# A change to a kernel

A Trainium2 kernel in Tile for eight cores. Each change is traced through the code before it is run; then its result is given, and at the end why.

## The inputs

From the reference program:

~~~python
kernel_name = 'mk_xattn_seq_d1_seqx_r2_40f633'
~~~

The reference program's inputs, by name, type and shape, before any split over the cores:

~~~text
x: bfloat16 [2, 2048, 640]
ctx_2048: bfloat16 [2, 154, 1024]
fside_S_0: bfloat16 [2048]
L0_xattn_W_q: bfloat16 [640, 640]
L0_xattn_W_k: bfloat16 [1024, 640]
L0_xattn_W_v: bfloat16 [1024, 640]
L0_xattn_W_k_ip: bfloat16 [1024, 640]
L0_xattn_W_v_ip: bfloat16 [1024, 640]
L0_xattn_W_out: bfloat16 [640, 640]
L0_xattn_b_out: bfloat16 [640]
~~~

## The kernel

This version passes the check below.

~~~python
from concourse import mybir
import concourse.bass as bass
from concourse.libnrt import PhysicalAddress, get_dma_mask_from_physical, logical_to_physical_core_id
F32 = mybir.dt.float32
BF = mybir.dt.bfloat16
AF = mybir.ActivationFunctionType
ALU = mybir.AluOpType
AX = mybir.AxisListType
ET = mybir.EngineType
EPS2 = 1e-24
LNS = 2.0 ** 20
SCALE = 32 ** -0.5
ZMIN, ZMAX = 1e-6, 1e15
RNMAX = (EPS2 * LNS) ** -0.5
GROUPS = [list(range(8))]
QUARTER = ("core_b", "hbm")
def input_shard_spec():
    return {
        "x": ("core_a", QUARTER, None),
        "ctx_2048": ("core_a", None, None),
        "fside_S_0": (QUARTER,),
        "L0_xattn_W_k": (None, QUARTER),
        "L0_xattn_W_v": (None, QUARTER),
        "L0_xattn_W_k_ip": (None, QUARTER),
        "L0_xattn_W_v_ip": (None, QUARTER),
    }
def _phys(arm, rank):
    base = arm.logical - arm.logical % 8
    return logical_to_physical_core_id(base + rank, arm.node_id_4, trn_type="TRN2")
def kernel(tc, ins, outs):
    nc = tc.nc
    out = outs[0]
    x = ins["x"].rearrange("b s c -> (b s) c").rearrange("(p k) c -> p k c", k=4)
    ctx = ins["ctx_2048"].rearrange("b t e -> (b t) e")
    out_t = out.rearrange("b s c -> (b s) c").rearrange("(r p k) c -> p r k c", p=128, k=4)
    with (
        tc.sbuf_pool(name="const", bufs=1) as cp,
        tc.sbuf_pool(name="work", bufs=2) as wp,
        tc.sbuf_pool(name="prod", bufs=8) as ep,
        tc.sbuf_pool(name="exact", bufs=1) as fp,
        tc.psum_pool(name="psc", bufs=2) as psc,
        tc.psum_pool(name="pgm", bufs=2) as pgm,
        tc.psum_pool(name="pgl", bufs=1) as pgl,
        tc.psum_pool(name="pvz", bufs=1) as pvz,
        tc.psum_pool(name="pmi", bufs=1) as pmi,
        tc.manual_schedule(engines={ET.PE, ET.Activation, ET.DVE, ET.Pool, ET.SP}),
    ):
        def ct(shape, dt, name):
            return cp.tile(shape, dt, name=name)
        V, A, T, P = nc.vector, nc.scalar, nc.tensor, nc.gpsimd
        ctxm = ct([128, 1024], BF, "ctxm")
        ctxl = ct([26, 1024], BF, "ctxl")
        wk, wv, wki, wvi = (ct([128, 8, 160], BF, n) for n in ("wk", "wv", "wki", "wvi"))
        wq = ct([128, 5, 640], BF, "wq")
        wout = ct([128, 5, 640], BF, "wout")
        xs = ct([128, 4, 640], BF, "xs")
        mask = ct([128, 4], BF, "mask")
        nc.sync.dma_start(out=ctxm[:], in_=ctx[0:128, :])
        nc.scalar.dma_start(out=ctxl[:], in_=ctx[128:154, :])
        for t, n in ((wk, "L0_xattn_W_k"), (wv, "L0_xattn_W_v"), (wki, "L0_xattn_W_k_ip"), (wvi, "L0_xattn_W_v_ip")):
            nc.sync.dma_start(out=t[:], in_=ins[n].rearrange("(p k) c -> p k c", k=8))
        nc.sync.dma_start(out=xs[:], in_=x)
        wq_t = ins["L0_xattn_W_q"].rearrange("(p k) c -> p k c", k=5)
        nc.sync.dma_start(out=wq[:, :, 0:256], in_=wq_t[:, :, 0:256])
        nc.sync.dma_start(out=wq[:, :, 256:640], in_=wq_t[:, :, 256:640])
        nc.sync.dma_start(out=mask[:], in_=ins["fside_S_0"].rearrange("(p k) -> p k", k=4))
        warm = ct([128, 512], BF, "warm")
        V.memset(warm[:], 0.0)
        ident = ct([128, 128], BF, "ident")
        P.memset(ident[:], 0.0)
        P.affine_select(out=ident[:], in_=ident[:], compare_op=ALU.not_equal, fill=1.0,
                        base=0, pattern=[[-1, 128]], channel_multiplier=1)
        ones = ct([128, 1], BF, "ones")
        kbd = ct([128, 5, 128], BF, "kbd")
        kip = ct([128, 5, 16], BF, "kip")
        vipt = ct([128, 480], BF, "vipt")
        gbd = ct([128, 128], BF, "gbd")
        bdv = ct([128, 5, 148], BF, "bdv")
        g2ml = ct([128, 32], BF, "g2ml")
        bdone = ct([128, 4], BF, "bdone")
        vmm = ct([128, 20, 37], BF, "vmm")
        V.memset(ones[:], 1.0)
        ipn = ct([68, 160], BF, "ipn")
        esel = ct([68, 8], BF, "esel")
        V.tensor_copy(esel[:, 0:4], ident[0:68, 64:68])
        V.tensor_copy(esel[:, 4:8], ident[0:68, 32:36])
        for t in (kbd, kip, vipt, gbd, g2ml, bdone, ipn):
            V.memset(t[:], 0.0)
        zsel = ct([128, 4], BF, "zsel")
        V.tensor_copy(zsel[:], ident[:, 22:128:32])
        for j in range(4):
            V.memset(bdone[32 * j:32 * j + 22, j:j + 1], 1.0)
            V.memset(gbd[32 * j:32 * j + 22, 32 * j + 22:32 * j + 23], 1.0)
        V.memset(g2ml[:, 22:23], 1.0)
        P.memset(bdv[:], 0.0)
        P.memset(vmm[:, :, 36:37], 1.0)
        for j in range(4):
            P.memset(bdv[32 * j:32 * j + 22, :, 37 * j + 36:37 * j + 37], 1.0)
        A.preload_act_table_set("natural_log_exp_and_others")
        pw = psc.tile([128, 512], F32, name="sc")
        for _ in range(8):
            T.matmul(pw[:], lhsT=warm[:, 0:128], rhs=warm[:], start=True, stop=True)
        junk = ct([26, 1024], BF, "junk")
        ssq = ct([26, 1], F32, "ssq")
        A.activation(junk[:], ctxl[:], AF.Square, accum_out=ssq[:])
        V.tensor_scalar(ssq[:], ssq[:], EPS2, None, ALU.max)
        rip = ct([26, 1], F32, "rip")
        A.activation(rip[:], ssq[:], AF.Ln, scale=LNS)
        A.activation(rip[:], rip[:], AF.Exp, scale=-0.5)
        rsel = ct([26, 4], BF, "rsel")
        V.tensor_scalar(rsel[:], ident[0:26, 22:26], rip[:], LNS ** 0.5, ALU.mult, ALU.mult)
        one26 = ct([26, 128], BF, "one26")
        V.memset(one26[:], 1.0)
        sel = ct([22, 4, 32], BF, "sel")
        V.memset(sel[:], 0.0)
        V.tensor_copy(sel[:, :, 0:22], ident[0:22, 0:22].unsqueeze(1).to_broadcast([22, 4, 22]))
        ctxT = ct([128, 8, 154], BF, "ctxT")
        for hf in range(4):
            pt = (psc if hf % 2 else pgm).tile([128, 2, 154], BF, name="sc" if hf % 2 else "gm")
            for k2 in range(2):
                k = hf * 2 + k2
                T.transpose(pt[:, k2, 0:128], ctxm[:, k::8], ident[:])
                T.transpose(pt[:, k2, 128:154], ctxl[:, k::8], ident[0:26, 0:26])
            (A.copy if hf in (1, 2) else V.tensor_copy)(ctxT[:, 2 * hf:2 * hf + 2, :], pt[:])
        kA = ct([128, 158], BF, "kA")
        kB = ct([32, 158], BF, "kB")
        vms = ct([128, 160], BF, "vms")
        vls = ct([22, 160], BF, "vls")
        pk = pvz.tile([128, 158], F32, name="vza")
        for k in range(8):
            T.matmul(pk[:, 0:150], lhsT=wk[:, k, 0:128], rhs=ctxT[:, k, 0:150], start=k == 0, stop=k == 7)
        pv = psc.tile([128, 160], F32, name="sc")
        for k in range(8):
            T.matmul(pv[:], lhsT=ctxT[:, k, 0:128], rhs=wv[:, k, :], start=k == 0, stop=k == 7)
        A.copy(vms[:], pv[:])
        p4 = pvz.tile([128, 160], F32, name="vzb")
        for k in range(8):
            for c0, w, lhsT, rhs in ((0, 22, ctxT[:, k, 128:150], wv[:, k, :]), (32, 4, ctxT[:, k, 150:154], wvi[:, k, :]),
                                     (64, 4, ctxT[:, k, 150:154], wki[:, k, :]), (96, 32, wk[:, k, 128:160], ctxT[:, k, 0:150])):
                T.matmul(p4[c0:c0 + w, 0:rhs.shape[-1]], lhsT=lhsT, rhs=rhs, start=k == 0, stop=k == 7, skip_group_check=True,
                         tile_position=(0, c0))
        V.tensor_copy(ipn[64:68, :], p4[64:68, :])
        V.tensor_copy(ipn[32:36, :], p4[32:36, :])
        V.tensor_copy(vls[:], p4[0:22, :])
        V.tensor_copy(kB[:, 0:150], p4[96:128, 0:150])
        pgx = pgm.tile([22, 26], F32, name="gm")
        for k in range(8):
            T.matmul(pgx[:], lhsT=ctxT[:, k, 128:150], rhs=ctxT[:, k, 128:154], start=k == 0, stop=k == 7)
        prip = pmi.tile([128, 4], F32, name="mi")
        T.matmul(prip[:], lhsT=one26[:], rhs=rsel[:], start=True, stop=True)
        pg = pgm.tile([128, 154], F32, name="gm")
        for k in range(8):
            T.matmul(pg[:], lhsT=ctxT[:, k, 0:128], rhs=ctxT[:, k, 0:154], start=k == 0, stop=k == 7)
        pi = pgl.tile([32, 8], F32, name="gl")
        T.matmul(pk[:, 150:158], lhsT=ipn[:, 0:128], rhs=esel[:], start=True, stop=True)
        T.matmul(pi[:], lhsT=ipn[:, 128:160], rhs=esel[:], start=True, stop=True)
        V.tensor_copy(kA[:], pk[:])
        V.tensor_copy(kB[:, 150:158], pi[:])
        kT = ct([128, 5, 158], BF, "kT")
        vm4 = ct([128, 640], BF, "vm4")
        vl4 = ct([22, 640], BF, "vl4")
        recv = [ct([128, 8, 640], BF, f"recv{i}") for i in range(4)]
        mine = [ct([128, 640], BF, f"mine{i}") for i in range(4)]
        with tc.collective(replica_groups=GROUPS, shared_outs=[kT[:], vm4[:], vl4[:], *[r[:] for r in recv]], sems=7) as cc:
            for arm in tc.SwitchCoreId([ET.Pool]):
                r = arm.logical % 8
                b, q = r // 4, r % 4
                me = _phys(arm, r)
                taken = 0
                transfers = []
                for q2 in range(4):
                    to = _phys(arm, b * 4 + q2)
                    pa = PhysicalAddress.from_phys(to, node_id=arm.node_id_4)
                    free = get_dma_mask_from_physical(me, to) & ~taken
                    es = [e for e in range(16) if free >> e & 1][:4]
                    assert len(es) == 4
                    m = sum(1 << e for e in es)
                    taken |= m
                    def D(ap):
                        return bass.Dst(ap, rid=pa.rid, pnc=pa.pnc, write_sem=cc.sems[4].sem)
                    pieces = [([vms[:]], [D(vm4[:, 160 * q:160 * q + 160])]),
                              ([vls[:]], [D(vl4[:, 160 * q:160 * q + 160])])]
                    for n in range(5):
                        g, j = divmod(5 * q + n, 4)
                        src = kA[32 * n:32 * n + 32, :] if n < 4 else kB[:]
                        pieces.append(([src], [D(kT[32 * j:32 * j + 32, g, :])]))
                    transfers.append(bass.RemoteDMATransfer(dma_engine_mask=m, pieces=pieces))
                cc.remote_dma_fused(transfers)
            P.memset(wout[0:1, 0, 0:1], 0.0)
            nc.sync.dma_start(out=wout[:], in_=ins["L0_xattn_W_out"].rearrange("(g p) c -> p g c", g=5))
            us = ct([81, 640], BF, "us")
            nc.sync.dma_start(out=us[80:81, :], in_=ins["L0_xattn_b_out"][:].unsqueeze(0))
            cc.wait_inc(cc.sems[4], 16, acquire=[kT[:], vm4[:], vl4[:]])
            xT = ct([128, 5, 512], BF, "xT")
            def xtr(k):
                pool, name = ((psc, "sc"), (psc, "sc"), (pvz, "vza"), (pvz, "vzb"), (pmi, "mi"))[k]
                pt = pool.tile([128, 512], BF, name=name)
                for st in range(4):
                    T.transpose(pt[:, st * 128:(st + 1) * 128], xs[:, st, k::5], ident[:])
                (V.tensor_copy if k % 2 == 0 else A.copy)(xT[:, k, :], pt[:])
            xtr(0)
            gls = ct([22, 26], BF, "gls")
            V.tensor_copy(gls[:], pgx[:])
            xtr(1)
            ripb = ct([128, 4], F32, "ripb")
            V.tensor_copy(ripb[:], prip[:])
            xtr(2)
            gmm = ct([128, 128], BF, "gmm")
            V.tensor_scalar(g2ml[:, 0:22], pg[:, 128:150], 2.0, None, ALU.mult)
            V.tensor_copy(gmm[:], pg[:, 0:128])
            V.tensor_tensor(vmm[:, :, 32:36], pg[:, 150:154].unsqueeze(1).to_broadcast([128, 20, 4]), ripb[:].unsqueeze(1).to_broadcast([128, 20, 4]), ALU.mult)
            xtr(3)
            pr = pgl.tile([128, 26], F32, name="gl")
            T.matmul(pr[:], lhsT=sel[:].rearrange("p a b -> p (a b)"), rhs=gls[:], start=True, stop=True)
            xtr(4)
            qT = ct([128, 5, 512], BF, "qT")
            def qproj(g):
                pq = (pgm if g == 0 else pmi).tile([128, 512], F32, name="gm" if g == 0 else "mi")
                for k in range(5):
                    T.matmul(pq[:], lhsT=wq[:, k, 128 * g:128 * g + 128], rhs=xT[:, k, :], start=k == 0, stop=k == 4)
                V.tensor_copy(qT[:, g, :], pq[:])
            qproj(0)
            for j in range(4):
                R = slice(32 * j, 32 * j + 32)
                P.tensor_copy(kbd[R, :, 32 * j:32 * j + 22], kT[R, :, 128:150])
            P.tensor_copy(vmm[:, :, 0:32], vm4[:].rearrange("p (h d) -> p h d", d=32))
            vlv = vl4[:].rearrange("p (g j d) -> p g j d", j=4, d=32)
            for j in range(4):
                R = slice(32 * j, 32 * j + 32)
                P.tensor_copy(bdv[32 * j:32 * j + 22, :, 37 * j:37 * j + 32], vlv[:, :, j, :])
            for j in range(4):
                R = slice(32 * j, 32 * j + 32)
                P.tensor_copy(kip[R, :, 4 * j:4 * j + 4], kT[R, :, 150:154])
            for j in range(4):
                R = slice(32 * j, 32 * j + 32)
                P.tensor_copy(vipt[R].rearrange("p (g c) -> p g c", c=96)[:, :, 4 * j:4 * j + 4], kT[R, :, 154:158])
            maskf = ct([128, 4], F32, "maskf")
            P.tensor_copy(maskf[:], mask[:])
            pipt = [ct([128, 81], BF, f"pip{n}") for n in range(2)]
            for t in pipt:
                P.memset(t[:, 80:81], 1.0)
            def build_us(hf):
                C = slice(320 * hf, 320 * hf + 320)
                pu = (psc if hf else pmi).tile([80, 320], F32, name="sc" if hf else "mi")
                for g in range(5):
                    T.matmul(pu[:], lhsT=vipt[:, 80 * g:80 * g + 80], rhs=wout[:, g, C], start=g == 0, stop=g == 4)
                V.tensor_copy(us[0:80, C], pu[:])
            em = [ct([128, 4, 512], BF, f"em{g}") for g in range(5)]
            eL = ct([128, 5, 512], BF, "eL")
            pL = ct([128, 5, 512], BF, "pL")
            pd0 = [ct([128, 4, 128], BF, f"pd0_{g}") for g in range(5)]
            gb0 = {g: ct([128, 4, 128], BF, f"gb0_{g}") for g in (0, 2)}
            rows = lambda i: slice(128 * i, 128 * i + 128)
            flat = lambda t: t.rearrange("p a b -> p (a b)")
            st_ = [dict() for _ in range(4)]
            def scores(g):
                ts = [pool.tile([128, 512], F32, name=name) for pool, name in ((psc, "sc"), (psc, "sc"), (pvz, "vza"), (pvz, "vzb"))]
                for j, t in enumerate(ts):
                    R = slice(32 * j, 32 * j + 32)
                    T.matmul(t[:], lhsT=kT[R, g, 0:128], rhs=qT[R, g, :], start=True, stop=True)
                for j, t in enumerate(ts):
                    A.activation(em[g][:, j, :], t[:], AF.Exp, scale=SCALE)
            def scores_left(g):
                t = pgm.tile([128, 512], F32, name="gm")
                T.matmul(t[:], lhsT=kbd[:, g, :], rhs=qT[:, g, :], start=True, stop=True)
                A.activation(eL[:, g, :], t[:], AF.Exp, scale=SCALE)
            def gram_left(g):
                gl = pgl.tile([128, 512], F32, name="gl")
                for j in range(4):
                    T.matmul(gl[32 * j:32 * j + 32, :], lhsT=g2ml[:], rhs=em[g][:, j, :], start=True, stop=False, skip_group_check=True)
                T.matmul(gl[:], lhsT=gbd[:], rhs=eL[:, g, :], start=False, stop=True, skip_group_check=True)
                V.tensor_tensor(pL[:, g, :], gl[:], eL[:, g, :], ALU.mult)
            def vz_of(i, g):
                S = st_[i]
                return (S["vza"], g) if g < 3 else (S["vzb"], g - 3)
            def gram_main(i, g, later=False):
                e = em[g][:, :, rows(i)]
                gm = pgm.tile([128, 4, 128], F32, name="gm")
                T.matmul(gm[:], lhsT=gmm[:], rhs=e, start=True, stop=True)
                st_[i]["pd", g] = pd = pd0[g] if i == 0 else ep.tile([128, 4, 128], BF, name="pd")
                if g in (0, 2):
                    gb = gb0[g] if i == 0 else ep.tile([128, 4, 128], BF, name="gb")
                    A.copy(gb[:], gm[:])
                    mult = lambda: P.tensor_tensor(pd[:], gb[:], e, ALU.mult)
                else:
                    mult = lambda: V.tensor_tensor(pd[:], gm[:], e, ALU.mult)
                if later:
                    return mult
                mult()
            def values(i, g):
                S = st_[i]
                if g == 0 and "vza" not in S:
                    S["vza"] = pvz.tile([128, 492], F32, name="vza")
                if g == 3 and "vzb" not in S:
                    S["vzb"] = pvz.tile([128, 428], F32, name="vzb")
                vz, gg = vz_of(i, g)
                ao = 444 if g < 3 else 296
                v = vz[:, 148 * gg:148 * gg + 148]
                T.matmul(v, lhsT=eL[:, g, rows(i)], rhs=bdv[:, g, :], start=gg == 0, stop=False, skip_group_check=True)
                for j in range(4):
                    T.matmul(v[:, 37 * j:37 * j + 37], lhsT=em[g][:, j, rows(i)], rhs=vmm[:, 4 * g + j, :], start=False, stop=True, skip_group_check=True)
                T.matmul(vz[:, ao + 16 * gg:ao + 16 * gg + 16], lhsT=qT[:, g, rows(i)], rhs=kip[:, g, :], start=False, stop=True, skip_group_check=True)
            def s_main(i, g):
                S = st_[i]
                if g == 0:
                    S["S"] = psc.tile([128, 20], F32, name="sc")
                pd = S["pd", g]
                for j in range(4):
                    c = 4 * g + j
                    T.matmul(S["S"][:, c:c + 1], lhsT=pd[:, j, :], rhs=ones[:], start=c == 0, stop=False, skip_group_check=True)
            def s_left(i):
                for g in range(5):
                    T.matmul(st_[i]["S"][:, 4 * g:4 * g + 4], lhsT=pL[:, g, rows(i)], rhs=bdone[:], start=False, stop=True, skip_group_check=True)
            okb = ct([128, 80], BF, "okb")
            def zsums(zs, g):
                for i in range(4):
                    c = 16 * g + 4 * i
                    T.matmul(zs[:, c:c + 4], lhsT=pL[:, g, rows(i)], rhs=zsel[:], start=c == 0, stop=True, skip_group_check=True)
            def zcheck(zs, c0, c1):
                zc = zs[:, c0:c1]
                ok = ct([128, c1 - c0], F32, f"ok{c0}")
                V.tensor_scalar(ok[:], zc, ZMIN, None, ALU.is_ge)
                V.scalar_tensor_tensor(okb[:, c0:c1], zc, ZMAX, ok[:], ALU.is_le, ALU.mult)
            def zcount():
                pc = pmi.tile([1, 80], F32, name="mi")
                T.matmul(pc[:], lhsT=ones[:], rhs=okb[:], start=True, stop=True)
                cnt = ct([1, 1], mybir.dt.int32, "cnt")
                with nc.allow_low_precision(reason="whole numbers up to 10240"):
                    V.tensor_reduce(cnt[:], pc[:], axis=AX.X, op=ALU.add)
                return cnt
            def exact(cnt):
                n_ok = nc.values_load(cnt[:], engines=(ET.PE, ET.Activation, ET.DVE, ET.Pool))
                with tc.If(n_ok < 10240, preferred_fallthrough_block=True):
                    for g in range(5):
                        t = psc.tile([128, 512], F32, name="sc")
                        T.matmul(t[:], lhsT=kbd[:, g, :], rhs=qT[:, g, :], start=True, stop=True)
                        low = fp.tile([128, 512], F32, name="low")
                        V.tensor_copy(low[:], t[:])
                        for j in range(4):
                            R, RL = slice(32 * j, 32 * j + 32), slice(32 * j, 32 * j + 22)
                            t = psc.tile([128, 512], F32, name="sc")
                            T.matmul(t[:], lhsT=kT[R, g, 0:128], rhs=qT[R, g, :], start=True, stop=True)
                            raw, mxa, lft, mxl = (fp.tile([128, 512], F32, name=n) for n in ("raw", "mxa", "lft", "mxl"))
                            V.tensor_copy(raw[:], t[:])
                            P.memset(lft[:], -3e38)
                            P.tensor_copy(lft[0:22], low[RL])
                            P.partition_all_reduce(mxl[:], lft[:], 128, bass.bass_isa.ReduceOp.max)
                            P.partition_all_reduce(mxa[:], raw[:], 128, bass.bass_isa.ReduceOp.max)
                            V.tensor_tensor(mxa[:], mxa[:], mxl[:], ALU.max)
                            V.tensor_tensor(raw[:], raw[:], mxa[:], ALU.subtract)
                            V.tensor_tensor(low[RL], low[RL], mxa[RL], ALU.subtract)
                            A.activation(em[g][:, j, :], raw[:], AF.Exp, scale=SCALE)
                        A.activation(eL[:, g, :], low[:], AF.Exp, scale=SCALE)
                        gram_left(g)
                        gram_main(0, g, later=g == 2)
                        values(0, g)
                    run(norm(0, 0), norm(0, 1))
            def state(i):
                S = st_[i]
                for n, sh, dt in (("zr", [128, 20], F32), ("zr2", [128, 20], F32), ("sn", [128, 20, 4], F32), ("rn", [128, 20], F32),
                                  ("at", [128, 20, 32], BF), ("asb", [128, 20, 4], F32)):
                    S[n] = wp.tile(sh, dt, name=n)
            def norm(i, part):
                S = st_[i]
                vz, h0, nh = (S["vzb"], 12, 8) if part else (S["vza"], 0, 12)
                H = slice(h0, h0 + nh)
                t = vz[:, 0:37 * nh].rearrange("p (h c) -> p h c", c=37)
                zr = S["zr"]
                def over_z(dst, src, w):
                    V.tensor_tensor(dst, src, zr[:, H].unsqueeze(2).to_broadcast([128, nh, w]), ALU.mult)
                return [lambda: V.reciprocal(zr[:, H], t[:, :, 36]),
                        lambda: V.tensor_copy(S["asb"][:, H, :], vz[:, 37 * nh:41 * nh].rearrange("p (h n) -> p h n", n=4)),
                        lambda: V.tensor_tensor(S["zr2"][:, H], zr[:, H], zr[:, H], ALU.mult),
                        lambda: over_z(S["sn"][:, H, :], t[:, :, 32:36], 4),
                        lambda: over_z(S["at"][:, H, :], t[:, :, 0:32], 32)]
            def at_pool(i, part):
                S = st_[i]
                vz, h0, nh = (S["vzb"], 12, 8) if part else (S["vza"], 0, 12)
                H = slice(h0, h0 + nh)
                if not part:
                    S["vs"] = wp.tile([128, 20, 32], F32, name="vs")
                A.copy(S["vs"][:, H, :], vz[:, 0:37 * nh].rearrange("p (h c) -> p h c", c=37)[:, :, 0:32])
                S["atp", part] = lambda: P.tensor_tensor(S["at"][:, H, :], S["vs"][:, H, :], S["zr"][:, H].unsqueeze(2).to_broadcast([128, nh, 32]), ALU.mult)
            def norms(i):
                rn = st_[i]["rn"]
                V.scalar_tensor_tensor(rn[:], st_[i]["S"][:], 1e-30, st_[i]["zr2"][:], ALU.max, ALU.mult)
                A.activation(rn[:], rn[:], AF.Ln, scale=LNS)
                A.activation(rn[:], rn[:], AF.Exp, scale=-0.5)
            def fuse(i):
                S = st_[i]
                f = wp.tile([128, 20, 4], F32, name="f")
                mx = wp.tile([128, 20], F32, name="mx")
                S["pe"] = pe = wp.tile([128, 20, 4], F32, name="pe")
                def last():
                    V.tensor_tensor(f[:], f[:], mx[:].unsqueeze(2).to_broadcast([128, 20, 4]), ALU.subtract)
                    A.activation(pe[:], f[:], AF.Exp, scale=0.5 * LNS ** 0.5)
                return [lambda: V.scalar_tensor_tensor(f[:], S["rn"][:].unsqueeze(2).to_broadcast([128, 20, 4]), RNMAX, S["sn"][:], ALU.min, ALU.mult),
                        lambda: V.scalar_tensor_tensor(f[:], S["asb"][:], 2.0 * SCALE * LNS ** -0.5, f[:], ALU.mult, ALU.add),
                        lambda: V.tensor_reduce(mx[:], f[:], axis=AX.X, op=ALU.max),
                        last]
            def ip_probs(i):
                S = st_[i]
                sm = wp.tile([128, 20], F32, name="sm")
                pip = pipt[i % 2][:, 0:80].rearrange("p (h n) -> p h n", n=4)
                return [lambda: V.tensor_reduce(sm[:], S["pe"][:], axis=AX.X, op=ALU.add),
                        lambda: V.reciprocal(sm[:], sm[:]),
                        lambda: V.scalar_tensor_tensor(pip, S["pe"][:], maskf[:, i:i + 1], sm[:].unsqueeze(2).to_broadcast([128, 20, 4]), ALU.mult, ALU.mult)]
            def run(*lists):
                for k in range(max(map(len, lists))):
                    for ops in lists:
                        if k < len(ops):
                            ops[k]()
            def tr_at(i, g0=0, g1=5):
                S = st_[i]
                pt = psc.tile([128, 5, 128], BF, name="sc")
                atf = flat(S["at"][:])
                for g in range(g0, g1):
                    T.transpose(pt[:, g, :], atf[:, 128 * g:128 * g + 128], ident[:])
                if g0 == 0:
                    S["aT"] = wp.tile([128, 5, 128], BF, name="aT")
                A.copy(S["aT"][:, g0:g1, :], pt[:, g0:g1, :])
            def tr_ip(i):
                S = st_[i]
                pt = psc.tile([81, 128], BF, name="sc")
                T.transpose(pt[:], pipt[i % 2][:], ident[:])
                S["pT"] = pT = wp.tile([81, 128], BF, name="pT")
                A.copy(pT[:], pt[:])
            def direct(i):
                return i > 0
            def residual(i, hf):
                S = st_[i]
                if i == 3:
                    po = (pgm if hf else pvz).tile([128, 320], F32, name="gm" if hf else "vza")
                else:
                    po = (pgl if hf else pmi).tile([128, 320], F32, name="gl" if hf else "mi")
                S["po", hf] = po
                if direct(i):
                    T.matmul(po[:], lhsT=ident[:], rhs=xs[:, i, 320 * hf:320 * hf + 320], start=True, stop=False)
            def outproj(i, hf, g0=0, g1=5):
                S = st_[i]
                for g in range(g0, g1):
                    T.matmul(S["po", hf][:], lhsT=S["aT"][:, g, :], rhs=wout[:, g, 320 * hf:320 * hf + 320], start=g == 0 and not direct(i), stop=False)
            def outproj_ip(i, hf):
                S = st_[i]
                C = slice(320 * hf, 320 * hf + 320)
                po = S["po", hf]
                T.matmul(po[:], lhsT=S["pT"][:], rhs=us[:, C], start=False, stop=True)
                if direct(i):
                    (V.tensor_copy if (i, hf) in ((2, 1), (3, 0)) else A.copy)(mine[i][:, C], po[:])
                else:
                    tmp = wp.tile([128, 320], F32, name="tmp")
                    A.copy(tmp[:], po[:])
                    P.tensor_tensor(mine[i][:, C], tmp[:], xs[:, i, C], ALU.add)
            def send(i, parts=((0, 640),)):
                for arm in tc.SwitchCoreId([ET.Pool, ET.SP]):
                    r = arm.logical % 8
                    root = _phys(arm, 0)
                    masks = [get_dma_mask_from_physical(_phys(arm, q), root) for q in range(8)]
                    arrivals = sum(bin(m).count("1") for m in masks[1:])
                    for n, (c0, c1) in enumerate(parts):
                        C = slice(c0, c1)
                        if r == 0:
                            nc.sync.dma_start(out=out_t[:, 0, i, C], in_=mine[i][:, C])
                        else:
                            pa = PhysicalAddress.from_phys(root, node_id=arm.node_id_4)
                            cc.remote_dma(recv[i][:, r, C], mine[i][:, C], remote_sem=cc.sems[i + n * (2 if i == 3 else 4)], pid=pa.pnc,
                                          routing_id=pa.rid, dma_engine_mask=masks[r])
                    if r == 0:
                        for n, (c0, c1) in enumerate(parts):
                            C = slice(c0, c1)
                            cc.wait_inc(cc.sems[i + n * (2 if i == 3 else 4)], arrivals, acquire=[recv[i][:, :, C]])
                            nc.sync.dma_start(out=out_t[:, 1:8, i, C], in_=recv[i][:, 1:8, C])
            def keep_busy(n):
                pw = psc.tile([128, 512], F32, name="sc")
                for _ in range(n):
                    T.matmul(pw[:], lhsT=warm[:, 0:128], rhs=warm[:], start=True, stop=True)
            qproj(1)
            for j in range(4):
                R = slice(32 * j, 32 * j + 32)
                V.tensor_copy(gbd[R, 32 * j:32 * j + 22], pr[R, 0:22])
            for j in range(4):
                R = slice(32 * j, 32 * j + 32)
                V.tensor_tensor(bdv[R, :, 37 * j + 32:37 * j + 36], pr[R, 22:26].unsqueeze(1).to_broadcast([32, 5, 4]), ripb[R].unsqueeze(1).to_broadcast([32, 5, 4]), ALU.mult)
            for g in range(5):
                scores(g)
                if 0 < g < 4:
                    gram_left(g - 1)
                scores_left(g)
                if g == 4:
                    gram_left(3)
                if g < 3:
                    qproj(g + 2)
                elif g == 3:
                    build_us(0)
            build_us(1)
            state(0)
            gram_left(4)
            gram_main(0, 0)
            gram_main(0, 1)
            values(0, 0)
            zs = psc.tile([128, 80], F32, name="sc")
            for g in range(5):
                zsums(zs, g)
            zcheck(zs, 0, 80)
            gram_main(0, 3)
            values(0, 1)
            cnt = zcount()
            gram_main(0, 4)
            values(0, 2)
            gram_2 = gram_main(0, 2, later=True)
            values(0, 3)
            values(0, 4)
            exact(cnt)
            run(norm(0, 0))
            run(norm(0, 1))
            gram_2()
            gram_main(1, 0)
            for g in (0, 1, 3):
                s_main(0, g)
            values(1, 0)
            values(1, 1)
            s_main(0, 2)
            for i in range(1, 4):
                p = i - 1
                state(i)
                s_main(p, 4)
                s_left(p)
                norms(p)
                gram_main(i, 1)
                values(i, 2)
                tr_at(p)
                gram_main(i, 2)
                run(fuse(p), norm(i, 0)[:4])
                gram_main(i, 3)
                values(i, 3)
                residual(p, 0)
                if i == 3:
                    break
                outproj(p, 0)
                run(ip_probs(p), norm(i, 0)[4:])
                gram_main(i, 4)
                values(i, 4)
                residual(p, 1)
                outproj(p, 1)
                s_main(i, 0)
                s_main(i, 1)
                values(i + 1, 0)
                tr_ip(p)
                gram_main(i + 1, 0)
                values(i + 1, 1)
                s_main(i, 2)
                s_main(i, 3)
                run(norm(i, 1))
                outproj_ip(p, 0)
                outproj_ip(p, 1)
                send(p)
            at_pool(3, 0)
            st_[3]["atp", 0]()
            outproj(2, 0, 0, 3)
            gram_main(3, 4)
            outproj(2, 0, 3, 5)
            values(3, 4)
            for g in range(5):
                s_main(3, g)
            s_left(3)
            zr, asb, zr2, sn = norm(3, 1)[:4]
            sm, rsm, pip = ip_probs(2)
            run([sm, zr, rsm, zr2, asb])
            at_pool(3, 1)
            st_[3]["atp", 1]()
            norms(3)
            run([pip, sn])
            residual(2, 1)
            outproj(2, 1)
            tr_ip(2)
            tr_at(3, 0, 3)
            outproj_ip(2, 0)
            run(fuse(3))
            outproj_ip(2, 1)
            send(2, ((0, 320), (320, 640)))
            residual(3, 1)
            tr_at(3, 3, 5)
            outproj(3, 1)
            residual(3, 0)
            run(ip_probs(3))
            outproj(3, 0, 0, 3)
            tr_ip(3)
            outproj(3, 0, 3, 4)
            outproj_ip(3, 1)
            outproj(3, 0, 4, 5)
            outproj_ip(3, 0)
            send(3, ((320, 640), (0, 320)))
~~~

## The check

Each version is built for the chip and then run in the instruction-level simulator with its race detector on. The run must end, and the outputs must be finite and agree with the reference within bounds. A version can fail by a data race, a semaphore race, a deadlock, NaN or inf, wrong values, a read of memory that it has not written, or a refusal by the build. The simulator fills memory that was never written with NaN and refuses most reads of bytes that still belong to an earlier tile. Tile gives a tile its slot at its first write; tiles of one tag take their slots in the order in which the code first writes them, while other ready work may be reordered; a deadlock over slots is found when the kernel is built.

## Change 1, to the kernel above

~~~diff
--- before.py
+++ after.py
@@ -161,7 +161,7 @@
         vl4 = ct([22, 640], BF, "vl4")
         recv = [ct([128, 8, 640], BF, f"recv{i}") for i in range(4)]
         mine = [ct([128, 640], BF, f"mine{i}") for i in range(4)]
-        with tc.collective(replica_groups=GROUPS, shared_outs=[kT[:], vm4[:], vl4[:], *[r[:] for r in recv]], sems=7) as cc:
+        with tc.collective(replica_groups=GROUPS, shared_outs=[kT[:], vm4[:], vl4[:], *[r[:] for r in recv]], sems=9) as cc:
             for arm in tc.SwitchCoreId([ET.Pool]):
                 r = arm.logical % 8
                 b, q = r // 4, r % 4
@@ -451,25 +451,28 @@
                     tmp = wp.tile([128, 320], F32, name="tmp")
                     A.copy(tmp[:], po[:])
                     P.tensor_tensor(mine[i][:, C], tmp[:], xs[:, i, C], ALU.add)
-            def send(i, parts=((0, 640),)):
+            def send(*blocks):
                 for arm in tc.SwitchCoreId([ET.Pool, ET.SP]):
                     r = arm.logical % 8
                     root = _phys(arm, 0)
                     masks = [get_dma_mask_from_physical(_phys(arm, q), root) for q in range(8)]
-                    arrivals = sum(bin(m).count("1") for m in masks[1:])
-                    for n, (c0, c1) in enumerate(parts):
-                        C = slice(c0, c1)
+                    for i in blocks:
+                        full, halves = ((0, 640, i),), ((0, 640, 4 + i),)
+                        if i == 3:
+                            halves = ((320, 640, 7), (0, 320, 8))
                         if r == 0:
-                            nc.sync.dma_start(out=out_t[:, 0, i, C], in_=mine[i][:, C])
+                            nc.sync.dma_start(out=out_t[:, 0, i, :], in_=mine[i][:])
+                            for q0, q1, parts in ((1, 4, full), (4, 8, halves)):
+                                arrivals = sum(bin(m).count("1") for m in masks[q0:q1])
+                                for c0, c1, n in parts:
+                                    got = recv[i][:, q0:q1, c0:c1]
+                                    cc.wait_inc(cc.sems[n], arrivals, acquire=[got])
+                                    nc.sync.dma_start(out=out_t[:, q0:q1, i, c0:c1], in_=got)
                         else:
                             pa = PhysicalAddress.from_phys(root, node_id=arm.node_id_4)
-                            cc.remote_dma(recv[i][:, r, C], mine[i][:, C], remote_sem=cc.sems[i + n * (2 if i == 3 else 4)], pid=pa.pnc,
-                                          routing_id=pa.rid, dma_engine_mask=masks[r])
-                    if r == 0:
-                        for n, (c0, c1) in enumerate(parts):
-                            C = slice(c0, c1)
-                            cc.wait_inc(cc.sems[i + n * (2 if i == 3 else 4)], arrivals, acquire=[recv[i][:, :, C]])
-                            nc.sync.dma_start(out=out_t[:, 1:8, i, C], in_=recv[i][:, 1:8, C])
+                            for c0, c1, n in full if r < 4 else halves:
+                                cc.remote_dma(recv[i][:, r, c0:c1], mine[i][:, c0:c1], remote_sem=cc.sems[n], pid=pa.pnc,
+                                              routing_id=pa.rid, dma_engine_mask=masks[r])
             def keep_busy(n):
                 pw = psc.tile([128, 512], F32, name="sc")
                 for _ in range(n):
@@ -577,7 +580,6 @@
             outproj_ip(2, 0)
             run(fuse(3))
             outproj_ip(2, 1)
-            send(2, ((0, 320), (320, 640)))
             residual(3, 1)
             tr_at(3, 3, 5)
             outproj(3, 1)
@@ -589,4 +591,4 @@
             outproj_ip(3, 1)
             outproj(3, 0, 4, 5)
             outproj_ip(3, 0)
-            send(3, ((320, 640), (0, 320)))
+            send(2, 3)
~~~

### Trace

**Step 1. The diff, hunk by hunk.**
- Hunk 1: `sems=7` becomes `sems=9`, so indices 0 to 8 exist. `shared_outs` is unchanged.
- Hunk 2: `send(i, parts)` becomes `send(*blocks)`. It touches `mine[i]`, `recv[i]`, `out_t` and `cc.sems[n]` with new values of n. The root's wait is split into source ranks 1 to 3 and 4 to 7.
- Hunk 3: `send(2, ((0, 320), (320, 640)))` is removed between `outproj_ip(2, 1)` and `residual(3, 1)`.
- Hunk 4: the last send becomes `send(2, 3)`.

No pool tag, PSUM bank or matmul changes.

**Step 2. Which calls remain?** In the loop, i runs 1, 2, 3. At i = 1, p = 0 gives `send(0)`. At i = 2, p = 1 gives `send(1)`. At i = 3 the loop breaks after `residual(p, 0)`. `send(2, 3)` follows at the end, so each of the four blocks is sent once.

**Step 3. Semaphore indices, by hand.** `full` is `((0, 640, i),)` and `halves` is `((0, 640, 4 + i),)`, replaced at i = 3.
- i = 0: ranks 1 to 3 use sems[0], ranks 4 to 7 use sems[4].
- i = 1: sems[1] and sems[5].
- i = 2: sems[2] and sems[6].
- i = 3: sems[3], then sems[7] for columns 320 to 640 and sems[8] for 0 to 320.

The highest index is 8 and `sems=9` covers it. The indices within the sends are all distinct.

**Step 4. Are the counts and regions of each wait matched?** The root takes `sum(bin(m).count("1") for m in masks[q0:q1])` with (1, 4) and (4, 8). A sender uses `dma_engine_mask=masks[r]`, and `full if r < 4 else halves` picks the same class. The removed code summed the same popcounts over `masks[1:]`, so each group's count is its share of that sum. For block 3, each of sems[7] and sems[8] gets one transfer from each of ranks 4 to 7, and each is waited on with the full count of those four. Regions: `recv[i][:, 1:4, 0:640]` and `recv[i][:, 4:8, c0:c1]` together cover ranks 1 to 7. The stores to `out_t[:, q0:q1, i, c0:c1]` have shape [128, 3 or 4, width], equal to `got`. Rank 0 stores its own 640 columns from `mine[i]`. The counts and coverage agree.

**Step 5. Does anything else use those indices?** The exchange of K and V before the attention uses one: `write_sem=cc.sems[4].sem` in `D(ap)`, followed on every core by `cc.wait_inc(cc.sems[4], 16, acquire=[kT[:], vm4[:], vl4[:]])`. In the removed code, `i + n * (2 if i == 3 else 4)` gave 0, 1, 2 and 6, 3 and 5. Index 4 was skipped. Now `4 + i` at i = 0 gives 4. So on rank 0, sems[4] receives two kinds of increment: the 16 of the exchange, four engines from each of ranks 0 to 3, and those of block 0 from ranks 4 to 7.

**Step 6. Can a block-0 increment reach rank 0 before its exchange wait is met?** The exchange goes to `_phys(arm, b * 4 + q2)`, with b = r // 4. Rank 0 therefore waits on data from ranks 0, 1, 2, 3 only, and rank 4 waits on data from ranks 4 to 7 only. After its own wait, rank 4 runs block 0 from its own `kT`, `vm4`, `vl4` and its inputs, then executes `cc.remote_dma(recv[0][:, 4, 0:640], ..., remote_sem=cc.sems[4], ...)` towards the root. No printed line between has rank 4 wait on anything from rank 0 that follows rank 0's `wait_inc(cc.sems[4], 16)`. Whatever handshake the collective makes at its start (not shown) concerns the receiver being ready, and that comes before the exchange, so it cannot follow the wait.

The schedule: rank 3 is slow, and rank 0 has 12 of its 16. Rank 4's block-0 transfer adds its engines' increments to rank 0's sems[4]. The wait for 16 can then pass without the last four engines' data, and `kT`, `vm4` or `vl4` are read with columns missing. The Trainium skill's page on DMA states the same arithmetic: where two DMAs in flight share one semaphore, a wait can be filled by the later one's completions, and each in-flight buffer should have its own. Nothing orders the two groups of increments with the first wait.

**Step 7. Does the long computation between close it?** In an even run, rank 4 reaches block 0's send after all scores, Gram products and value products, long after rank 0's exchange has normally landed. Likely values would then be right, since the second wait counts the further arrivals. That is timing, not an order, and a race detector works from order. Later blocks do not repeat the fault: sems[5] to sems[8] have no other users.

**Step 8. The delayed send of block 2.** Is `mine[2]` rewritten before the later send? Each `mine{i}` is its own tile in a pool with `bufs=1` and distinct names, and only `outproj_ip(2, hf)` writes it. `recv[2]` is likewise separate. On the root, SP stores `mine[2]`, waits for sems[2] and sems[6], then handles block 3. Senders issue blocks 2 and 3 without waiting on the root, so no cycle arises.

**Step 9. Legality.** `remote_dma` still moves [128, 640] or [128, 320] bf16 between SBUF tiles, and the stores go SBUF to DRAM. Only the slices differ. No compute operand is new.

**Step 10. Weighing.** Builder, counts, coverage and liveness hold. The one fault is sems[4] on rank 0: the exchange wait can be met by block-0 increments from ranks 4 to 7, which no line orders after it. Wrong values would need an unlucky schedule, while the missing order is there on every schedule. The forecast is a semaphore race reported on sems[4].

Verdict before the run: it fails with a semaphore race (chance of passing: 6 in 100).

### Result

The version failed with a semaphore race.

~~~text
concourse.bass_interp.WorkerRaceCondition: Worker process crashed during simulation: 1 (exit code 1)
Worker 1 raised bass_rust.SemaphoreRace: core 4 (I-1801) increments semaphore 105:collective_4_88 from 16 to 24 and is ordered neither after Pool's earlier waits for it nor after every update those waits counted: on hardware it may be what one of them saw instead.
~~~

## Trying a fix

Steps 5 and 6 found it: semaphore 105, `collective_4_88`, is `sems[4]`; 16 is the count of the exchange, and core 4's block-0 transfer, indexed by `4 + i`, raises it to 24. The halves need indices 5 to 9, hence ten slots.

~~~diff
--- before.py
+++ after.py
@@ -162,5 +162,5 @@
         recv = [ct([128, 8, 640], BF, f"recv{i}") for i in range(4)]
         mine = [ct([128, 640], BF, f"mine{i}") for i in range(4)]
-        with tc.collective(replica_groups=GROUPS, shared_outs=[kT[:], vm4[:], vl4[:], *[r[:] for r in recv]], sems=9) as cc:
+        with tc.collective(replica_groups=GROUPS, shared_outs=[kT[:], vm4[:], vl4[:], *[r[:] for r in recv]], sems=10) as cc:
             for arm in tc.SwitchCoreId([ET.Pool]):
                 r = arm.logical % 8
@@ -458,7 +458,7 @@
                     masks = [get_dma_mask_from_physical(_phys(arm, q), root) for q in range(8)]
                     for i in blocks:
-                        full, halves = ((0, 640, i),), ((0, 640, 4 + i),)
+                        full, halves = ((0, 640, i),), ((0, 640, 5 + i),)
                         if i == 3:
-                            halves = ((320, 640, 7), (0, 320, 8))
+                            halves = ((320, 640, 8), (0, 320, 9))
                         if r == 0:
                             nc.sync.dma_start(out=out_t[:, 0, i, :], in_=mine[i][:])
~~~

The exchange keeps `sems[4]` alone. Ranks 1 to 3 use indices 0 to 3, and ranks 4 to 7 use 5, 6, 7, then 8 and 9 for block 3, so each index has one wait that counts all its increments. Regions, masks and counts stay as traced. The new risk is one more semaphore than the change asked for, and a fault in the grouped send that the first report hid; both look small. Chance of passing: 90 in 100.

The patched version passed the check.

The pass confirms that a separate index for each group of senders removes the reported race, and it shows no second fault; the patched version was not run on a chip. The patch cures the fault. It adds no ordering and keeps the split waits and the late send of block 2, at the price of one more semaphore. Moving the exchange's `write_sem` and its `cc.wait_inc` to index 9 instead would also separate the two users; no run tested that.

## Why change 1 failed

A remote increment that a wait did not count is safe only when it is ordered after that wait or after the increments that it counted; the detector reports one that has neither order whichever side of the wait it lands on. That rule is settled from the tools' source. Before the change, index 4 was skipped by the sends, so no block's increment could meet the exchange's count.

On a chip only the checker objects at ordinary timing, since the increment follows rank 4's whole block 0; the message's "on hardware it may be what one of them saw instead" needs one of the exchange's transfers to rank 0, such as rank 3's, delayed beyond that, not run.

The trace in hindsight. The forecast was right. Steps 5 and 6 decided it, and both hold: the removed code skipped index 4, and the exchange stays inside each group of four ranks. In the reported run the increment landed after the exchange's count was complete, as step 7 expected of an even run. Step 6 left the collective's start handshake unseen; the message settles that it gives no order here. The patched version keeps the split waits and the delayed send of block 2, and its pass agrees with steps 4 and 8.

To carry over. When a change renumbers a collective's semaphores, list every user of each index, including a `write_sem` far above. If two groups of transfers share one, look for an order between the second group's increments and the first group's wait, or the increments which that wait counts, on the receiving core.
